# A change to a kernel

A Trainium2 kernel in raw Bass. Each change is traced through the code before it is run; then its result is given, and at the end why.

## The inputs

The reference program's inputs, by name, type and shape:

~~~text
dense_ctx: float32 [512, 16]
ids: int32 [512, 39]
tbl_0: float32 [125000, 16]
tbl_1: float32 [125000, 16]
tbl_2: float32 [1250, 16]
tbl_3: float32 [1250, 16]
tbl_4: float32 [12500, 16]
tbl_5: float32 [1000, 16]
tbl_6: float32 [1250, 16]
tbl_7: float32 [125000, 16]
tbl_8: float32 [1000, 16]
tbl_9: float32 [1000, 16]
tbl_10: float32 [1000, 16]
tbl_11: float32 [1250, 16]
tbl_12: float32 [1250, 16]
tbl_13: float32 [1250, 16]
tbl_14: float32 [1250, 16]
tbl_15: float32 [1250, 16]
tbl_16: float32 [12500, 16]
tbl_17: float32 [1000, 16]
tbl_18: float32 [12500, 16]
tbl_19: float32 [1000, 16]
tbl_20: float32 [1250, 16]
tbl_21: float32 [125000, 16]
tbl_22: float32 [125000, 16]
tbl_23: float32 [125000, 16]
tbl_24: float32 [1250, 16]
tbl_25: float32 [125000, 16]
tbl_26: float32 [125000, 16]
tbl_27: float32 [1000, 16]
tbl_28: float32 [125000, 16]
tbl_29: float32 [12500, 16]
tbl_30: float32 [12500, 16]
tbl_31: float32 [1000, 16]
tbl_32: float32 [1250, 16]
tbl_33: float32 [12500, 16]
tbl_34: float32 [12500, 16]
tbl_35: float32 [125000, 16]
tbl_36: float32 [1250, 16]
tbl_37: float32 [125000, 16]
tbl_38: float32 [1250, 16]
W_top1: float32 [400, 512]
b_top1: float32 [512]
W_top2: float32 [512, 256]
b_top2: float32 [256]
W_top3: float32 [256, 1]
L0_rec_W0: float32 [128, 1521]
L0_rec_b0: float32 [128]
L0_rec_W1: float32 [128, 4992]
L0_rec_b1: float32 [128]
L0_rec_W2: float32 [128, 4992]
L0_rec_b2: float32 [128]
~~~

## The kernel

This version passes the check below. Parts that the changes do not touch are left out, as marked.

~~~python
from contextlib import ExitStack
import concourse.bass as bass
from concourse import mybir
F32 = mybir.dt.float32
F32R = mybir.dt.float32r
I32 = mybir.dt.int32
ALU = mybir.AluOpType
ACT = mybir.ActivationFunctionType
AX = mybir.AxisListType
P = 128
BATCH, FIELDS, DIM, HID = 512, 39, 16, 128
CTX = 16
TOP1, TOP2 = 512, 256
TILE_B = P // DIM
TILES = 4
GROUP_B = TILE_B * TILES
GROUP_N = P * TILES
GROUPS = BATCH // GROUP_B
NT = GROUPS * TILES
QUARTERS = P // GROUP_B
PER_Q = -(-FIELDS // QUARTERS)
SHORT_Q = FIELDS - PER_Q * (QUARTERS - 1)
COLS = QUARTERS * PER_Q
REPS, CHUNKS = 3, 7
ROWS = REPS * FIELDS
LAST_ROWS = 2 * FIELDS
HALF = (FIELDS - 1) // 2
BANK_F = 4
BANKS = -(-FIELDS // BANK_F)
LAST_F = FIELDS - BANK_F * (BANKS - 1)
GRAM = FIELDS + 1
ACT_BANKS = (1, 2, 4, 5, 7, 8, 9)
DVE_BANKS = (0, 3, 6)
N_ACT, N_DVE = len(ACT_BANKS), len(DVE_BANKS)
ACT_RING, DVE_RING = 4, 2
RING = ACT_RING + DVE_RING
N_ACC = 2
BEGINS = DVE_BANKS[0:N_ACC]
PARTS = N_ACC * BANK_F + 1
DVE_ORDER = (("sum before", 8), ("scale", 0), ("sum before", 9), ("scale", 3), ("sum", 1), ("sum", 2),
             ("sum", 4), ("fold before", 0), ("scale", 6), ("sum", 5), ("sum", 7), ("sum", 6))
SEAM_ORDER = tuple(x for x in DVE_ORDER if x[0] != "fold before") + (("fold before", 0),)
SUM_ORDER = (1, 2, 4, 5, 7, 6, 8, 9)
N_SUM = len(SUM_ORDER)
GRAM_AT = 3
GRAM_COPY_AT = 4
GATHERS_OF_TILE = (2, 4, 4, 0)
LAYER0_SLOTS = ((0, GRAM_AT), (0, 9), (1, 4), (1, 8), (2, 4), (2, 9), (3, 4))
HIGH_SLOT = (3, 4)
FIRST_LAYER0_SLOTS = ((1, 8), (2, 0), (2, 2), (2, 5), (2, 8), (3, 1), (3, 4))
SECOND_LAYER0_SLOTS = ((0, 9), (1, 4), (1, 8), (2, 2), (2, 6), (2, 9), (3, 4))
FIRST_DIMS_SLOT = (1, 4)
NEXT_DIMS = 3
AGAIN_Q = 2
ROWS_D = FIELDS + AGAIN_Q * PER_Q
STORES = QUARTERS + AGAIN_Q
# ... lines 57 to 59 left out
LOW_AT = 4
Z0_TILE = 1
DIMS_SLOT = (0, 2)
Z0_HIGH_SLOT = (2, 7)
WARM = 24
DIMS_TURN = 7
EARLY = 4
THREE = (4, 5)
TWICE = (4,)
STACKED = CHUNKS - 1
SPLIT = THREE + (STACKED,)
ACT_HIGH = {5: (1, 7), 6: (1, 9)}
FIRST_SPLIT = 2
PLAIN = 8
SPLIT_RING = 4
CTX_AT = (0, 32, 64)
CTX_ROWS = CTX_AT[2] + CTX
H1_AT, H2_AT = 0, TOP1 // P
CTX_TURN_SLOT, CTX_COPY_SLOT = (1, 1), (1, 2)
def fields_of(m):
    return BANK_F if m < BANKS - 1 else LAST_F
def tower(nc, dense_ctx, ids, table, bases, W_top1, b_top1, W_top2, b_top2, W_top3,
          W0, b0, W1, b1, W2, b2, out):
    ctx = ExitStack()
    with ctx:
        def sb(name, shape, dt=F32):
            return ctx.enter_context(nc.sbuf_tensor(name, shape, dt))
        def pb(name):
            return ctx.enter_context(nc.psum_tensor(name, [P, 512], F32))
        def sem(name):
            return ctx.enter_context(nc.semaphore(name))
# ... lines 91 to 105 left out
        w0t = sb("w0t", [ROWS, CHUNKS, HID])
        w1h = sb("w1h", [P, FIELDS * HID], F32R)
        w1l = sb("w1l", [P, FIELDS * HID], F32R)
        w2t = sb("w2t", [P, FIELDS, HID])
        b1c = sb("b1c", [P, HID])
        acc = [sb(f"acc{u}", [P, HID, PARTS]) for u in range(2)]
        x2 = [sb(f"x2_{u}", [P, HID]) for u in range(2)]
        bdiag = [sb(f"bdiag{u}", [P, TILE_B, GRAM]) for u in range(2)]
        spare = [sb(f"spare{i}", [P, BATCH], F32R) for i in range(8)]
        ctx_wide = sb("ctx_wide", [P, TOP1], F32R)
        ctx_tall = sb("ctx_tall", [P, BATCH], F32R)
        gram = sb("gram", [P, GRAM, BATCH])
        z0 = sb("z0", [P, BATCH])
        x1s = sb("x1s", [P, GROUP_B, DIM])
        b0c = sb("b0c", [P, 1])
        b2c = sb("b2c", [P, 1])
        b2s = sb("b2s", [P, 1])
        wt3 = sb("wt3", [P, TOP2 // P])
        bt1 = sb("bt1", [P, TOP1 // P])
        bt2 = sb("bt2", [P, TOP2 // P])
        dctx = sb("dctx", [P, BATCH // P, CTX_ROWS])
        yrow = x0r[0:1, :]
        flat = gram[:, :, :].rearrange("p c b -> p (c b)")
        w1raw = flat[:, 0:FIELDS * HID]
        w0raw = flat[:, 10240:10240 + FIELDS * FIELDS]
        w0sym = flat[:, 12288:12288 + CHUNKS * ROWS]
        pairs = late[0:ROWS, :].rearrange("p (c n) -> p c n", c=CHUNKS)
        wt1 = late[:, 0:3 * TOP1].rearrange("p (c n) -> p c n", c=3)
        wt2 = late[:, 3 * TOP1:3 * TOP1 + TOP1 // P * TOP2].rearrange("p (c n) -> p c n", n=TOP2)
        wt1c = late[0:CTX_ROWS, 5 * GROUP_N:6 * GROUP_N]
        wt1h, wt1l = spare[0:3], spare[3:6]
        z1_at, z2_at = (slice(k * BATCH, (k + 1) * BATCH) for k in range(SPLIT_RING - 2, SPLIT_RING))
        zh = [spare[6][:, :], w1h[:, z1_at], w1h[:, z2_at]]
        zl = [spare[7][:, :], w1l[:, z1_at], w1l[:, z2_at]]
        h1 = [gram[:, H1_AT + c, :] for c in range(TOP1 // P)]
        h2 = [gram[:, H2_AT + c, :] for c in range(TOP2 // P)]
        ctx_w = ctx_wide[0:CTX_ROWS, :]
        ctx_x = ctx_tall[0:CTX_ROWS, :]
        w0h = ctx_wide[:, :].rearrange("p (i h) -> p i h", h=HID)
        w0l = ctx_tall[:, :].rearrange("p (i h) -> p i h", h=HID)
        pair_h = [spare[2 * i] for i in range(len(SPLIT))]
        pair_l = [spare[2 * i + 1] for i in range(len(SPLIT))]
        low_tmp = pair_l[-1]
        shifted = [flat[:, 13312 + i * TILES * ROWS:13312 + (i + 1) * TILES * ROWS].rearrange("p (t r) -> p t r", t=TILES)
                   for i in range(4)]
        w2h, w2l = w1h, w1l
        gram_h = [b[:, :] for b in x1h] + [w1h[:, i * BATCH:(i + 1) * BATCH] for i in range(SPLIT_RING - 2)]
        gram_l = [b[:, :] for b in x1l] + [w1l[:, i * BATCH:(i + 1) * BATCH] for i in range(SPLIT_RING - 2)]
        x0d = nc.dram_tensor("x0_scratch", [2, ROWS_D, GROUP_N], F32, kind="Internal").ap()
        yb = [pb(f"yb{i}") for i in range(RING)]
        ya, yd = yb[0:ACT_RING], yb[ACT_RING:RING]
        p0 = pb("p0")
        pq = pb("pq")
        ids_in = sem("ids_in")
        ids_rest = sem("ids_rest")
        idx_ready = sem("idx_ready")
        gathered = [sem(f"gathered{u}") for u in range(2)]
        embq_ready = sem("embq_ready")
        embt_in = sem("embt_in")
        w0_in = sem("w0_in")
        w1_in = sem("w1_in")
        w2_in = [sem(f"w2_in{h}") for h in range(len(W2_PIECES) - 1)]
        w2_turned = sem("w2_turned")
        w2_back = sem("w2_back")
        shifted_ready = sem("shifted_ready")
        shifted_turned = sem("shifted_turned")
        small_in = sem("small_in")
        b1_in = sem("b1_in")
        dense_in = sem("dense_in")
        consts = sem("consts")
        w0_sym = sem("w0_sym")
# ... lines 177 to 193 left out
        w0_stacked = sem("w0_stacked")
        pair_high = sem("pair_high")
        pair_high_by_pool = sem("pair_high_by_pool")
        pair_low = sem("pair_low")
        pair_stacked = sem("pair_stacked")
        x1h_ready = sem("x1h_ready")
        x1l_ready = sem("x1l_ready")
        z0_ready = sem("z0_ready")
        bank_ready = sem("bank_ready")
        act_scaled = sem("act_scaled")
        dve_scaled = sem("dve_scaled")
        summed = sem("summed")
        x2_ready = sem("x2_ready")
        bdiag_ready = sem("bdiag_ready")
        gram_done = sem("gram_done")
        gram_copied = sem("gram_copied")
        w2_high = sem("w2_high")
        w2_low = sem("w2_low")
        gram_high = sem("gram_high")
        gram_low = sem("gram_low")
        gram_used = sem("gram_used")
        z2_done = sem("z2_done")
        late_clear = sem("late_clear")
        dense_split = sem("dense_split")
        ctx_in = sem("ctx_in")
        ctx_turned = sem("ctx_turned")
        ctx_high = sem("ctx_high")
        ctx_low = sem("ctx_low")
        z0_part = sem("z0_part")
        z_high = sem("z_high")
        z_low = sem("z_low")
        z1_low = sem("z1_low")
        z2_low = sem("z2_low")
        bias_ready = sem("bias_ready")
        h1_done = sem("h1_done")
        h1_ready = sem("h1_ready")
        h2_done = sem("h2_done")
        h2_ready = sem("h2_ready")
        y_done = sem("y_done")
        y_ready = sem("y_ready")
        y_out = sem("y_out")
        def y_bank(t, m):
            if m in ACT_BANKS:
                return ya[(t * N_ACT + ACT_BANKS.index(m)) % ACT_RING]
            return yd[(t * N_DVE + DVE_BANKS.index(m)) % DVE_RING]
        def sums_by(T, m):
            return T * N_SUM + SUM_ORDER.index(m) + 1
        ACT_SPLIT = tuple(c for c in SPLIT if c in ACT_HIGH)
        POOL_SPLIT = tuple(c for c in SPLIT if c not in ACT_HIGH)
        def highs(g, c):
            by = ACT_SPLIT if c in ACT_SPLIT else POOL_SPLIT
            return (g - FIRST_SPLIT) * len(by) + by.index(c) + 1
        def lows(g, c):
            return (g - FIRST_SPLIT) * len(SPLIT) + SPLIT.index(c) + 1
        def at_least(T, n):
            return not isinstance(T, int) or T >= n
        W_BANKS = -(-FIELDS // 4)
        W0_BANKS = -(-CHUNKS // 4)
        TURNS = W0_BANKS + W_BANKS + W2_FIRST
        def w2_columns(b0, b1):
            return slice(4 * b0 * HID, min(4 * b1, FIELDS) * HID)
        def w2_piece(b):
            return sum(b >= cut for cut in W2_PIECES[1:])
        def w2_before(T, m):
            return sum(slot < (T, m) for slot in W2_SLOTS)
        def split_weights(b):
            j = PLAIN + 4 * b
            return j * HID, min(j + 4, FIELDS) * HID
        W2_SPLITS = -(-(FIELDS - PLAIN) // 4)
        w2flat = w2t[:, :, :].rearrange("p j h -> p (j h)")
        def samples(eng, g, u, quarters):
            for h in quarters:
                eng.dma_start(embt[u * GROUP_B:(u + 1) * GROUP_B, :, h * PER_Q:(h + 1) * PER_Q],
                              embq[u][h * GROUP_B:(h + 1) * GROUP_B, :, :]).then_inc(embt_in, 16)
        def columns(eng, dst, u, done, tiles):
            for t in tiles:
                b = u * GROUP_B + t * TILE_B
                eng.dma_start(dst[:, t, :], embt[b:b + TILE_B, :, :]).then_inc(done, 16)
        block = ctx.enter_context(nc.Block())
        @block.sync
        def _(sp):
# ... lines 275 to 279 left out
            sp.dma_start(w2flat[:, w], W2[:, w]).then_inc(w2_in[0], 16)
            with nc.allow_non_contiguous_dma(reason="a few bias columns"):
                sp.dma_start(wt3[:, :], W_top3.rearrange("(c p) n -> p (c n)", p=P)).then_inc(small_in, 16)
                sp.dma_start(bt1[:, :], b_top1.rearrange("(c p) -> p c", p=P)).then_inc(small_in, 16)
                sp.dma_start(bt2[:, :], b_top2.rearrange("(c p) -> p c", p=P)).then_inc(small_in, 16)
            def store_rows(g, u):
                if at_least(g, 3):
                    sp.wait_ge(pairs_ready, (g - 1) * CHUNKS)
                    sp.sem_inc(sp_waited, 1)
                for k in range(STORES):
                    q = k % QUARTERS
                    n = PER_Q if q < QUARTERS - 1 else SHORT_Q
                    row = q * PER_Q + k // QUARTERS * FIELDS
                    first = x0d[u, row:row + n, :]
                    dst = bass.AP(first.tensor, first.offset, [[DIM, GROUP_B], [GROUP_N, n], [1, DIM]])
                    sp.dma_start(dst, emb[u][q * GROUP_B:(q + 1) * GROUP_B, 0:n, :]).then_inc(x0d_out, 16)
            def load_rows(g, u):
                sp.wait_ge(x0d_out, g * (16 * STORES))
                sp.sem_inc(sp_waited, 1)
                sp.wait_ge(pairs_ready, g * CHUNKS)
                first = x0d[u, 0:FIELDS, :]
                sp.dma_start(x0r[0:ROWS, :], bass.AP(first.tensor, first.offset, [[0, REPS], [GROUP_N, FIELDS], [1, GROUP_N]])
                             ).then_inc(x0r_in, 16)
            def stack_pairs(g):
                i = SPLIT.index(STACKED)
                sp.wait_ge(pair_low, lows(g, STACKED))
                sp.dma_start(pair_h[i][LAST_ROWS:ROWS, :].bitcast(F32), pair_h[i][0:FIELDS, :].bitcast(F32)).then_inc(pair_stacked, 16)
                sp.dma_start(pair_l[i][LAST_ROWS:ROWS, :].bitcast(F32), pair_h[i][FIELDS:LAST_ROWS, :].bitcast(F32)).then_inc(pair_stacked, 16)
            def stack_weights():
                i = SPLIT.index(STACKED)
                sp.wait_ge(w0_low, len(SPLIT))
                sp.dma_start(w0h[LAST_ROWS:ROWS, i, :].bitcast(F32), low_tmp[0:FIELDS, 0:HID].bitcast(F32)).then_inc(w0_stacked, 16)
                sp.dma_start(w0l[LAST_ROWS:ROWS, i, :].bitcast(F32), low_tmp[FIELDS:LAST_ROWS, 0:HID].bitcast(F32)).then_inc(w0_stacked, 16)
            def load_rolled(g, u):
                for h, (c0, c1) in enumerate(((0, EARLY), (EARLY, CHUNKS))):
                    if h == 1 and at_least(g, FIRST_SPLIT + 1):
                        stack_pairs(g - 1)
                    sp.wait_ge(l0_done if h == 1 else l0_early, g)
                    for q in range(REPS):
                        n = c1 - c0 - (1 if q == REPS - 1 and c1 == CHUNKS else 0)
                        first = x0d[u, c0 + CHUNKS * q:c0 + CHUNKS * q + FIELDS, :]
                        row = first.ap[0][0]
                        src = bass.AP(first.tensor, first.offset, [[row, FIELDS], [row, n], [1, GROUP_N]])
                        sp.dma_start(pairs[q * FIELDS:(q + 1) * FIELDS, c0:c0 + n, :], src).then_inc(rolled_in[h], 16)
            def load_w2(h):
                w = w2_columns(W2_PIECES[h], W2_PIECES[h + 1])
                sp.dma_start(w2flat[:, w], W2[:, w]).then_inc(w2_in[h], 16)
            def prepare(g, u):
                sp.wait_ge(embq_ready, g + 1)
                samples(sp, g, u, range(QUARTERS))
                store_rows(g, u)
                load_rows(g, u)
                load_rolled(g, u)
# ... lines 333 to 368 left out
            sp.wait_ge(l0_done, GROUPS)
            sp.dma_start(wt1, W_top1[0:3 * P, :].rearrange("(c p) n -> p c n", p=P)).then_inc(dense_in, 16)
            sp.wait_ge(late_clear, 1)
            for at in CTX_AT:
                sp.dma_start(wt1c[at:at + CTX, :], W_top1[3 * P:3 * P + CTX, :]).then_inc(dense_in, 16)
            sp.dma_start(wt2, W_top2.rearrange("(c p) n -> p c n", p=P)).then_inc(dense_in, 16)
            sp.wait_ge(y_ready, 1)
            sp.dma_start(out.rearrange("b n -> n b"), yrow).then_inc(y_out, 16)
            sp.wait_ge(y_out, 16)
        @block.gpsimd
        def _(pool):
            def rows_of(g, u):
                pool.tensor_tensor(idx[u][:, 0:SHORT_Q], ids_all[:, g, 0:SHORT_Q] if isinstance(g, int) else
                                   ids_all[:, bass.ds(g, 1), 0:SHORT_Q].rearrange("p g i -> p (g i)"),
                                   base[:, 0:SHORT_Q], ALU.add).then_inc(idx_ready, 1)
                n = (QUARTERS - 1) * GROUP_B
                pool.tensor_tensor(idx[u][0:n, SHORT_Q:PER_Q], ids_all[0:n, g, SHORT_Q:PER_Q] if isinstance(g, int) else
                                   ids_all[0:n, bass.ds(g, 1), SHORT_Q:PER_Q].rearrange("p g i -> p (g i)"),
                                   base[0:n, SHORT_Q:PER_Q], ALU.add).then_inc(idx_ready, 1)
            def gather(u, i):
                n = P if i < SHORT_Q else (QUARTERS - 1) * GROUP_B
                pool.indirect_dma_start(emb[u][0:n, i, :], None, table[:, :],
                                        bass.IndirectOffsetOnAxis(idx[u][0:n, i:i + 1], 0)).then_inc(gathered[u], 16)
# ... lines 392 to 426 left out
            def spread(g, t, u):
                T = g * TILES + t
                if t == 0:
                    pool.wait_ge(x0t_in[u], (g + 2 - u) * (8 * TILES))
                if at_least(T, 2):
                    pool.wait_ge(gram_done, T - 1)
                pool.tensor_tensor(bdiag[t % 2][:, :, 0:FIELDS],
                                   mask[:, :, None].to_broadcast([P, TILE_B, FIELDS]),
                                   x0t[u][:, t, None, 0:FIELDS].to_broadcast([P, TILE_B, FIELDS]),
                                   ALU.mult).then_inc(bdiag_ready, 1)
            def sum_dims(g, u):
                steps = DIM.bit_length() - 1
                pool.wait_ge(x1l_ready, g + 1)
                pool.tensor_tensor(x1s[:, :, :], x1h[u][:, :].bitcast(F32).rearrange("p (b d) -> p b d", d=DIM),
                                   x1l[u][:, :].bitcast(F32).rearrange("p (b d) -> p b d", d=DIM), ALU.add).then_inc(z0_part, 1)
                for k in range(1, steps):
                    n = DIM >> k
                    pool.wait_ge(z0_part, g * steps + k)
                    pool.tensor_tensor(x1s[:, :, 0:n], x1s[:, :, 0:n], x1s[:, :, n:2 * n], ALU.add).then_inc(z0_part, 1)
                pool.wait_ge(z0_part, (g + 1) * steps)
                pool.tensor_tensor(z0[:, bass.ds(g * GROUP_B, GROUP_B)], x1s[:, :, 0], x1s[:, :, 1], ALU.add).then_inc(z0_ready, 1)
            def pair_chunk(g, c):
                rows = ROWS if c < CHUNKS - 1 else LAST_ROWS
                if c == 0:
                    pool.wait_ge(x0r_in, g * 16)
                if c in (0, EARLY):
                    pool.wait_ge(rolled_in[c // EARLY], g * (16 * REPS))
                if c in TWICE and at_least(g, FIRST_SPLIT):
                    pool.tensor_tensor(pair_h[SPLIT.index(c)][0:rows, :], pairs[0:rows, c, :], x0r[0:rows, :],
                                       ALU.mult).then_inc(pair_high_by_pool, 1)
                    pool.wait_ge(pair_high_by_pool, highs(g, c))
                pool.tensor_tensor(pairs[0:rows, c, :], pairs[0:rows, c, :], x0r[0:rows, :],
                                   ALU.mult).then_inc(pairs_ready, 1)
            def low_weights():
                for i, c in enumerate(SPLIT):
                    rows = ROWS if c < CHUNKS - 1 else LAST_ROWS
                    dst = w0l[0:rows, i, :] if c != STACKED else low_tmp[0:rows, 0:HID]
                    pool.wait_ge(w0_high, i + 1)
                    pool.tensor_tensor(dst, w0t[0:rows, c, :], w0h[0:rows, i, :].bitcast(F32), ALU.subtract).then_inc(w0_low, 1)
            def low_pairs(g, c):
                if not at_least(g, FIRST_SPLIT):
                    return
                rows = ROWS if c < CHUNKS - 1 else LAST_ROWS
                h, l = pair_h[SPLIT.index(c)], pair_l[SPLIT.index(c)]
                if c in TWICE:
                    pool.wait_ge(pairs_ready, g * CHUNKS + c + 1)
                else:
                    pool.wait_ge(pair_high, highs(g, c))
                pool.tensor_tensor(l[0:rows, :], pairs[0:rows, c, :], h[0:rows, :].bitcast(F32),
                                   ALU.subtract).then_inc(pair_low, 1)
            def period(g, u, after):
                todo = list(range(PER_Q)) if after > 2 else []
# ... lines 479 to 514 left out
            def split_dense(t):
                if t == 0:
                    pool.wait_ge(dense_in, 16 * 5)
                    for c in range(3):
                        pool.tensor_copy(wt1h[c][:, :], wt1[:, c, :]).then_inc(dense_split, 1)
                if t == 1:
                    pool.wait_ge(dense_split, 3)
                    for c in range(3):
                        pool.tensor_tensor(wt1l[c][:, :], wt1[:, c, :], wt1h[c][:, :].bitcast(F32),
                                           ALU.subtract).then_inc(dense_split, 1)
                if t == 2:
                    low = slice(CTX_AT[2], CTX_AT[2] + CTX)
                    pool.wait_ge(late_clear, 1)
                    pool.tensor_copy(ctx_w[:, :], wt1c).then_inc(dense_split, 1)
                    pool.wait_ge(dense_split, 7)
                    pool.tensor_tensor(ctx_w[low, :], wt1c[low, :], ctx_w[low, :].bitcast(F32), ALU.subtract).then_inc(dense_split, 1)
                    pool.wait_ge(dense_split, 8)
            for t in range(TILES):
# ... lines 533 to 536 left out
            pool.wait_ge(z_high, 1)
            pool.tensor_tensor(zl[0], z0[:, :], zh[0].bitcast(F32), ALU.subtract).then_inc(z_low, 1)
        @block.scalar
        def _(act):
            act.dma_start(base[:, :], bases).then_inc(ids_in, 16)
            act.wait_ge(ids_in, 16 * 2)
            with nc.allow_non_contiguous_dma(reason="a few bias columns"):
                act.dma_start(b0c[:, :], b0.rearrange("(p n) -> p n", n=1)).then_inc(small_in, 16)
                act.dma_start(b2c[:, :], b2.rearrange("(p n) -> p n", n=1)).then_inc(small_in, 16)
            act.dma_start(b1c[:, :], b1.rearrange("(a h) -> a h", a=1).to_broadcast([P, HID])).then_inc(b1_in, 16)
            def copy_weights(n):
                act.wait_ge(w_turned, n + 1)
                if n < W0_BANKS:
                    for i in range(4 * n, min(4 * n + 4, CHUNKS)):
                        rows = ROWS if i < CHUNKS - 1 else LAST_ROWS
                        op = act.activation(w0t[0:rows, i, :], yb[n % RING][0:rows, (i % 4) * HID:(i % 4 + 1) * HID], ACT.Copy)
                    op.then_inc(w_hi, 1)
                else:
                    j = 4 * (n - W0_BANKS)
                    w = min(4, FIELDS - j) * HID
                    act.activation(w1h[:, j * HID:j * HID + w], yb[n % RING][:, 0:w], ACT.Copy).then_inc(w_hi, 1)
            def copy_fields():
                act.wait_ge(x0_turned, 1)
                act.activation(x0r[:, :], pq[0:ROWS, :], ACT.Copy).then_inc(x0r_ready, 1)
            def dims_outside(g, half_g, u):
                act.wait_ge(gathered[u], (half_g + 1) * (16 * PER_Q))
                if at_least(g, 2):
                    act.wait_ge(embt_in, (g - 1) * (16 * QUARTERS))
                act.activation(embq[u][:, :, :], emb[u][:, :, :].rearrange("p i d -> p d i"),
                               ACT.Copy).then_inc(embq_ready, 1)
            def three_times():
                act.wait_ge(x0a_in, 16 * TILES)
                act.activation(x0t3[:, :, :].rearrange("p t (r j) -> p t r j", r=REPS),
                               x0a[:, :, None, 0:FIELDS].to_broadcast([P, TILES, REPS, FIELDS]),
                               ACT.Copy).then_inc(x0t3_ready, 1)
            def shift_fields(c):
                reps = REPS if c < CHUNKS - 1 else REPS - 1
                first = x0t3[:, :, c:c + FIELDS]
                rows, tiles, cols = first.ap
                if c == 0:
                    act.wait_ge(x0t3_ready, 1)
                if c >= len(shifted):
                    act.wait_ge(shifted_turned, c - len(shifted) + 1)
                act.activation(shifted[c % len(shifted)][:, :, 0:reps * FIELDS].rearrange("p t (r j) -> p t r j", r=reps),
                               bass.AP(first.tensor, first.offset, [rows, tiles, [CHUNKS, reps], cols]),
                               ACT.Copy).then_inc(shifted_ready, 1)
            def copy_w2(b):
                w = w2_columns(b, b + 1)
                act.wait_ge(w2_turned, b - W2_FIRST + 1)
                act.activation(w2flat[:, w], pq[:, 0:w.stop - w.start], ACT.Copy).then_inc(w2_back, 1)
            def high_part(g, u):
                act.wait_ge(l0_done, g + 1)
                if at_least(g, 2):
                    act.wait_ge(bank_ready, (g - 1) * (TILES * BANKS))
                act.activation(x1h[u][:, :], p0[:, :], ACT.Identity, bias=b0c[:, :]).then_inc(x1h_ready, 1)
            def copy_gram(T):
                act.wait_ge(gram_done, T + 1)
                act.activation(gram[:, :, bass.ds(T * TILE_B, TILE_B)],
                               pq[:, 0:TILE_B * GRAM].rearrange("p (b c) -> p c b", c=GRAM),
                               ACT.Copy).then_inc(gram_copied, 1)
            def high_weights():
                for i, c in enumerate(SPLIT):
                    rows = ROWS if c < CHUNKS - 1 else LAST_ROWS
                    op = act.activation(w0h[0:rows, i, :], w0t[0:rows, c, :], ACT.Copy)
                    if c == STACKED:
                        op = act.activation(w0l[0:rows, i, :], w0t[0:rows, c, :], ACT.Copy)
                    op.then_inc(w0_high, 1)
            def high_pairs(g, c):
                rows = ROWS if c < CHUNKS - 1 else LAST_ROWS
                act.wait_ge(pairs_ready, g * CHUNKS + c + 1)
                act.activation(pair_h[SPLIT.index(c)][0:rows, :], pairs[0:rows, c, :], ACT.Copy).then_inc(pair_high, 1)
            def scale(g, t, u, m):
                T = g * TILES + t
                if t == 0 and m == ACT_BANKS[0]:
                    act.wait_ge(x0t_in[u], (g + 2 - u) * (8 * TILES))
                act.wait_ge(bank_ready, T * BANKS + m + 1)
                y = y_bank(t, m)
                for i in range(fields_of(m)):
                    j = BANK_F * m + i
                    part = y[:, i * HID:(i + 1) * HID]
                    op = act.activation(part, part, ACT.Copy, scale=x0t[u][:, t, j:j + 1])
                op.then_inc(act_scaled, 1)
            def period(g, half_g, u, more):
                for t in range(TILES):
                    T = g * TILES + t
                    for m in range(BANKS):
# ... lines 623 to 635 left out
                        if more == 0 and (t, m) == CTX_COPY_SLOT:
                            act.wait_ge(ctx_turned, 1)
                            act.activation(ctx_x[:, :], p0[0:CTX_ROWS, :], ACT.Copy).then_inc(ctx_high, 1)
                        if more == 0 and (t, m) == Z0_HIGH_SLOT:
                            act.wait_ge(z0_ready, GROUPS)
                            act.activation(zh[0], z0[:, :], ACT.Copy).then_inc(z_high, 1)
                        if m == GRAM_COPY_AT and at_least(T, 2):
                            copy_gram(T - 2)
# ... lines 644 to 660 left out
            act.wait_ge(small_in, 16 * 5)
            act.activation(b2s[:, :], b2c[:, :], ACT.Copy, scale=float(DIM)).then_inc(bias_ready, 1)
            act.wait_ge(b1_in, 16)
            for u in range(2):
                act.activation(acc[u][:, :, PARTS - 1], b1c[:, :], ACT.Copy).then_inc(bias_ready, 1)
            high_weights()
            high_part(0, 0)
            period(0, 0, 0, 2)
            period(1, 0, 1, 2)
            for it in range(1, GROUPS // 2 - 1):
                period(it * 2, it, 0, 2)
                period(it * 2 + 1, it, 1, 2)
            period(GROUPS - 2, GROUPS // 2 - 1, 0, 1)
            period(GROUPS - 1, GROUPS // 2 - 1, 1, 0)
            def w2_high_part(b):
                lo, hi = split_weights(b)
                if b == 0:
                    act.wait_ge(bank_ready, NT * BANKS)
                act.activation(w2h[:, lo:hi], w2flat[:, lo:hi], ACT.Copy).then_inc(w2_high, 1)
            def gram_high_part(i):
                r = i % SPLIT_RING
                if i == 0:
                    act.wait_ge(gram_copied, NT)
                if i >= SPLIT_RING:
                    act.wait_ge(gram_used, i - SPLIT_RING + 1)
                act.activation(gram_h[r], gram[:, PLAIN + i, :], ACT.Copy).then_inc(gram_high, 1)
            copy_gram(NT - 2)
            for b in range(W2_SPLITS // 2):
                w2_high_part(b)
            copy_gram(NT - 1)
            for i in range(FIELDS - PLAIN):
                gram_high_part(i)
                if 1 <= i <= W2_SPLITS - W2_SPLITS // 2:
                    w2_high_part(W2_SPLITS // 2 + i - 1)
                if i == 2 * SPLIT_RING:
                    act.activation(zh[1], gram[:, FIELDS, :], ACT.Copy).then_inc(z_high, 1)
            act.wait_ge(z2_done, 1)
            act.activation(zh[2], p0[:, :], ACT.Identity, bias=b2s[:, :]).then_inc(z_high, 1)
            for c in range(TOP1 // P):
                act.wait_ge(h1_done, c + 1)
                act.activation(h1[c], yb[c][:, :], ACT.Relu, bias=bt1[:, c:c + 1]).then_inc(h1_ready, 1)
            for c in range(TOP2 // P):
                act.wait_ge(h2_done, c + 1)
                act.activation(h2[c], yd[c][:, :], ACT.Relu, bias=bt2[:, c:c + 1]).then_inc(h2_ready, 1)
            act.wait_ge(y_done, 1)
            act.activation(yrow, p0[0:1, :], ACT.Copy).then_inc(y_ready, 1)
        @block.vector
        def _(dve):
            dve.wait_ge(w0_in, 16)
            step = FIELDS + 1
            def cut(at, n):
                return w0raw[:, at:at + step * (n - 1) + 1:step]
            for s in range(HALF + 1):
                at = (s % CHUNKS) * ROWS + (s // CHUNKS) * FIELDS
                n = FIELDS - s
                if s == 0:
                    dve.tensor_copy(w0sym[:, at:at + FIELDS], cut(0, FIELDS)).then_inc(w0_sym, 1)
                else:
                    dve.tensor_tensor(w0sym[:, at:at + n], cut(s, n), cut(FIELDS * s, n), ALU.add).then_inc(w0_sym, 1)
                    dve.tensor_tensor(w0sym[:, at + n:at + FIELDS], cut(step * n + s - FIELDS, s),
                                      cut(step * n + FIELDS * (s - FIELDS), s), ALU.add).then_inc(w0_sym, 1)
            def low_weights(n):
                j = 4 * ((n - W0_BANKS) % W_BANKS)
                w = min(4, FIELDS - j) * HID
                dve.wait_ge(w_turned, n + 1)
                if n >= W0_BANKS + W_BANKS:
                    dve.tensor_copy(w2flat[:, j * HID:j * HID + w], yb[n % RING][:, 0:w]).then_inc(w_lo, 1)
                    return
                dve.wait_ge(w_hi, n + 1)
                dve.tensor_tensor(w1l[:, j * HID:j * HID + w], yb[n % RING][:, 0:w],
                                  w1h[:, j * HID:j * HID + w].bitcast(F32), ALU.subtract).then_inc(w_lo, 1)
            def low_part(g, u):
                dve.wait_ge(x1h_ready, g + 1)
                dve.scalar_tensor_tensor(out=x1l[u][:, :], in0=p0[:, :], scalar=b0c[:, :],
                                         in1=x1h[u][:, :].bitcast(F32), op0=ALU.add,
                                         op1=ALU.subtract).then_inc(x1l_ready, 1)
            def parts(y, n):
                return y[:, 0:n * HID].rearrange("p (j h) -> p h j", h=HID)
            def scale(g, t, u, m):
                T = g * TILES + t
# ... lines 741 to 755 left out
            def add_bank(T, t, m):
# ... lines 757 to 767 left out
                part = acc[t % 2][:, :, at:at + n]
                dve.tensor_tensor(part, part, parts(y_bank(t, m), n), ALU.add).then_inc(summed, 1)
            def fold(T, t):
                dve.wait_ge(summed, (T + 1) * N_SUM)
                if at_least(T, 2):
                    dve.wait_ge(gram_done, T - 1)
                dve.tensor_reduce(x2[t % 2][:, :], acc[t % 2][:, :, :], AX.X, ALU.add).then_inc(x2_ready, 1)
            def period(g, u, more):
                for t in range(TILES):
                    T = g * TILES + t
                    for kind, m in SEAM_ORDER if t == TILES - 1 and more else DVE_ORDER:
# ... lines 779 to 789 left out
                        if not more and t == 1 and (kind, m) == ("sum", LOW_AT):
                            low = slice(CTX_AT[1], CTX_AT[1] + CTX)
                            dve.wait_ge(ctx_high, 1)
                            dve.tensor_tensor(ctx_x[low, :], p0[low, :], ctx_x[low, :].bitcast(F32),
                                              ALU.subtract).then_inc(ctx_low, 1)
            for n in range(W0_BANKS, TURNS):
                low_weights(n)
            dve.wait_ge(x0r_ready, 1)
            for c in range(CHUNKS):
                rows = ROWS if c < CHUNKS - 1 else LAST_ROWS
                dve.wait_ge(shifted_turned, c + 1)
                dve.tensor_tensor(pairs[0:rows, c, :], yb[(TURNS + c) % RING][0:rows, :], x0r[0:rows, :],
                                  ALU.mult).then_inc(pairs_ready, 1)
            low_part(0, 0)
            dve.wait_ge(bias_ready, 3)
            period(0, 0, True)
            period(1, 1, True)
            with dve.Fori(1, GROUPS // 2 - 1) as it:
                period(it * 2, 0, True)
                period(it * 2 + 1, 1, True)
            period(GROUPS - 2, 0, True)
            period(GROUPS - 1, 1, False)
            for kind, m in DVE_ORDER:
                if kind == "sum before":
                    add_bank(NT - 1, TILES - 1, m)
            fold(NT - 1, TILES - 1)
            def w2_low_part(b):
                lo, hi = split_weights(b)
                dve.wait_ge(w2_high, b + 1)
                dve.tensor_tensor(w2l[:, lo:hi], w2flat[:, lo:hi], w2h[:, lo:hi].bitcast(F32),
                                  ALU.subtract).then_inc(w2_low, 1)
            for b in range(W2_SPLITS // 2):
                w2_low_part(b)
            for i in range(FIELDS - PLAIN):
                r = i % SPLIT_RING
                if i >= SPLIT_RING:
                    dve.wait_ge(gram_used, i - SPLIT_RING + 1)
                dve.wait_ge(gram_high, i + 1)
                dve.tensor_tensor(gram_l[r], gram[:, PLAIN + i, :], gram_h[r].bitcast(F32),
                                  ALU.subtract).then_inc(gram_low, 1)
                if 1 <= i <= W2_SPLITS - W2_SPLITS // 2:
                    w2_low_part(W2_SPLITS // 2 + i - 1)
                if i == 3 * SPLIT_RING:
                    dve.wait_ge(z_high, 2)
                    dve.tensor_tensor(zl[1], gram[:, FIELDS, :], zh[1].bitcast(F32), ALU.subtract).then_inc(z1_low, 1)
            dve.wait_ge(z_high, 3)
            dve.scalar_tensor_tensor(out=zl[2], in0=p0[:, :], scalar=b2s[:, :], in1=zh[2].bitcast(F32),
                                     op0=ALU.add, op1=ALU.subtract).then_inc(z2_low, 1)
        @block.tensor
        def _(pe):
            pe.wait_ge(consts, 9)
            pe.wait_ge(w0_sym, 2 * HALF + 1)
            def wait_bank(n):
                if n < W0_BANKS + RING:
                    if n >= RING:
                        pe.wait_ge(w_hi, n - RING + 1)
                else:
                    pe.wait_ge(w_lo, n - RING - W0_BANKS + 1)
            def turn_weights(n):
                if n >= RING:
                    wait_bank(n)
                if n == W0_BANKS:
                    pe.wait_ge(w1_in, 16)
                if n == W0_BANKS + W_BANKS:
                    pe.wait_ge(w2_in[0], 16)
                if n < W0_BANKS:
                    for i in range(4 * n, min(4 * n + 4, CHUNKS)):
                        rows = ROWS if i < CHUNKS - 1 else LAST_ROWS
                        op = pe.transpose(yb[n % RING][0:rows, (i % 4) * HID:(i % 4 + 1) * HID],
                                          w0sym[:, i * ROWS:i * ROWS + rows], ident[:, :])
                else:
                    raw = w1raw if n < W0_BANKS + W_BANKS else w2flat
                    j0 = 4 * ((n - W0_BANKS) % W_BANKS)
                    for j in range(j0, min(j0 + 4, FIELDS)):
                        op = pe.transpose(yb[n % RING][:, (j - j0) * HID:(j - j0 + 1) * HID],
                                          raw[:, j * HID:(j + 1) * HID], ident[:, :])
                op.then_inc(w_turned, 1)
            def turn_fields():
                pe.wait_ge(x0t3_ready, 1)
                for t in range(TILES):
                    op = pe.transpose(pq[0:ROWS, t * P:(t + 1) * P], x0t3[:, t, :], ident[:, :])
                op.then_inc(x0_turned, 1)
            def turn_shifted(c):
                rows = ROWS if c < CHUNKS - 1 else LAST_ROWS
                y = yb[(TURNS + c) % RING]
                pe.wait_ge(shifted_ready, c + 1)
                if c < RING:
                    pe.wait_ge(w_lo, TURNS + c - RING - W0_BANKS + 1)
                else:
                    pe.wait_ge(pairs_ready, c - RING + 1)
                for t in range(TILES):
                    op = pe.transpose(y[0:rows, t * P:(t + 1) * P], shifted[c % len(shifted)][:, t, 0:rows], ident[:, :])
                op.then_inc(shifted_turned, 1)
            def turn_w2(T, m, b):
                pe.wait_ge(w2_in[w2_piece(b)], 16)
                if b > W2_FIRST:
                    pe.wait_ge(w2_back, b - W2_FIRST)
                for j in range(4 * b, min(4 * b + 4, FIELDS)):
                    op = pe.transpose(pq[:, (j % 4) * HID:(j % 4 + 1) * HID], w2t[:, j, :], ident[:, :])
                op.then_inc(w2_turned, 1)
            def layer0(g, c):
# ... lines 891 to 894 left out
                if c in SPLIT and at_least(g, FIRST_SPLIT):
# ... lines 896 to 903 left out
                    if c == STACKED:
                        pe.wait_ge(pair_stacked, (g - FIRST_SPLIT + 1) * (16 * 2))
                        pe.matmul(p0[:, :], wh, h, start=False, stop=False)
                        op = pe.matmul(p0[:, :], wl, l, start=False, stop=True)
                    else:
                        if c in ACT_SPLIT:
                            pe.wait_ge(pair_high, highs(g, c))
                        else:
                            pe.wait_ge(pair_high_by_pool, highs(g, c))
                        pe.matmul(p0[:, :], wh, h, start=False, stop=False)
                        pe.matmul(p0[:, :], wl, h, start=False, stop=False)
                        pe.wait_ge(pair_low, lows(g, c))
                        op = pe.matmul(p0[:, :], wh, l, start=False, stop=False)
                else:
                    pe.wait_ge(pairs_ready, g * CHUNKS + c + 1)
# ... lines 919 to 924 left out
            def gram_product(T, p):
                pe.wait_ge(x2_ready, T + 1)
                pe.wait_ge(bdiag_ready, T + 1)
                if at_least(T, 1):
                    pe.wait_ge(gram_copied, T)
                pe.matmul(pq[:, 0:TILE_B * GRAM], x2[p][:, :], bdiag[p][:, :, :].rearrange("p b c -> p (b c)"),
                          start=True, stop=True).then_inc(gram_done, 1)
            def bank_free(T, m):
                if m in BEGINS:
                    pe.wait_ge(dve_scaled, T * N_DVE + BEGINS.index(m) + 1)
                else:
                    pe.wait_ge(summed, sums_by(T, m))
            def layer1_bank(g, t, u, m, low=None):
                T = g * TILES + t
# ... lines 939 to 946 left out
                at = BANK_F * m * HID
                cols = slice(t * P, (t + 1) * P)
                hi, lo = x1h[u][:, cols], x1l[u][:, cols]
                pe.matmul(y[:, 0:w], hi, w1h[:, at:at + w], start=True, stop=False)
                pe.matmul(y[:, 0:w], hi, w1l[:, at:at + w], start=False, stop=False)
                if low is not None:
                    pe.wait_ge(x1l_ready, low)
                pe.matmul(y[:, 0:w], lo, w1h[:, at:at + w], start=False,
                          stop=True).then_inc(bank_ready, 1)
            def period(g, u, more):
                pe.wait_ge(x1h_ready, g + 1)
                for t in range(TILES):
                    T = g * TILES + t
                    for m in range(BANKS):
# ... lines 961 to 971 left out
                        if (t, m) == CTX_TURN_SLOT and more == 0:
                            pe.wait_ge(ctx_in, 16 * 3)
                            pe.wait_ge(x1l_ready, GROUPS)
                            for c in range(BATCH // P):
                                op = pe.transpose(p0[0:CTX_ROWS, c * P:(c + 1) * P], dctx[:, c, :], ident[:, :])
                            op.then_inc(ctx_turned, 1)
# ... lines 978 to 1001 left out
            def layer2_plain(h):
                cols = slice(h * BATCH // 2, (h + 1) * BATCH // 2)
                for j in range(PLAIN):
                    pe.matmul(p0[:, cols], w2t[:, j, :], gram[:, j, cols], start=(h == 0 and j == 0), stop=False)
            pe.wait_ge(ctx_low, 1)
            pe.wait_ge(gram_copied, NT // 2)
            layer2_plain(0)
            def first_terms(c):
                cols = slice(c * P, (c + 1) * P)
                pe.matmul(yb[c][:, :], wt1h[0][:, cols], zh[0], start=True, stop=False)
                pe.matmul(yb[c][:, :], wt1l[0][:, cols], zh[0], start=False, stop=False)
                pe.matmul(yb[c][:, :], wt1h[0][:, cols], zl[0], start=False, stop=False)
                pe.matmul(yb[c][:, :], ctx_w[:, cols], ctx_x[:, :], start=False, stop=False)
            pe.wait_ge(z_high, 1)
            pe.wait_ge(z_low, 1)
            pe.wait_ge(dense_split, 8)
            pe.wait_ge(summed, NT * N_SUM)
            first_terms(0)
            gram_product(NT - 1, 1)
            for c in range(1, TOP1 // P):
                first_terms(c)
            pe.wait_ge(gram_copied, NT)
            layer2_plain(1)
            for i in range(FIELDS - PLAIN):
                r, j = i % SPLIT_RING, PLAIN + i
                w = slice(j * HID, (j + 1) * HID)
                pe.wait_ge(w2_high, i // 4 + 1)
                pe.wait_ge(gram_high, i + 1)
                pe.matmul(p0[:, :], w2h[:, w], gram_h[r], start=False, stop=False)
                pe.wait_ge(w2_low, i // 4 + 1)
                pe.matmul(p0[:, :], w2l[:, w], gram_h[r], start=False, stop=False)
                pe.wait_ge(gram_low, i + 1)
                op = pe.matmul(p0[:, :], w2h[:, w], gram_l[r], start=False, stop=(j == FIELDS - 1))
                op.then_inc(z2_done if j == FIELDS - 1 else gram_used, 1)
            pe.wait_ge(z_high, 2)
            pe.wait_ge(z1_low, 1)
            for c in range(TOP1 // P):
                cols = slice(c * P, (c + 1) * P)
                pe.matmul(yb[c][:, :], wt1h[1][:, cols], zh[1], start=False, stop=False)
                pe.matmul(yb[c][:, :], wt1l[1][:, cols], zh[1], start=False, stop=False)
                pe.matmul(yb[c][:, :], wt1h[1][:, cols], zl[1], start=False, stop=False)
            pe.wait_ge(z_high, 3)
            for c in range(TOP1 // P):
                cols = slice(c * P, (c + 1) * P)
                pe.matmul(yb[c][:, :], wt1h[2][:, cols], zh[2], start=False, stop=False)
                pe.matmul(yb[c][:, :], wt1l[2][:, cols], zh[2], start=False, stop=False)
            pe.wait_ge(z2_low, 1)
            pe.wait_ge(dense_in, 16 * 5)
            for c in range(TOP1 // P):
                pe.matmul(yb[c][:, :], wt1h[2][:, c * P:(c + 1) * P], zl[2], start=False,
                          stop=True).then_inc(h1_done, 1)
            for c in range(TOP1 // P):
                pe.wait_ge(h1_ready, c + 1)
                for o in range(TOP2 // P):
                    op = pe.matmul(yd[o][:, :], wt2[:, c, o * P:(o + 1) * P], h1[c],
                                   start=(c == 0), stop=(c == TOP1 // P - 1))
                    if c == TOP1 // P - 1:
                        op.then_inc(h2_done, 1)
            for c in range(TOP2 // P):
                pe.wait_ge(h2_ready, c + 1)
                op = pe.matmul(p0[0:1, :], wt3[:, c:c + 1], h2[c], start=(c == 0), stop=(c == TOP2 // P - 1))
            op.then_inc(y_done, 1)
_REST = ["W_top1", "b_top1", "W_top2", "b_top2", "W_top3", "L0_rec_W0", "L0_rec_b0",
         "L0_rec_W1", "L0_rec_b1", "L0_rec_W2", "L0_rec_b2"]
def kernel(**inputs):
    import numpy as _np
    import concourse.bacc as _bacc
    from concourse import mybir as _mybir
    from concourse.bass_utils import run_bass_kernel_spmd as _run
    nc = _bacc.Bacc("TRN2", target_bir_lowering=False, num_devices=1,
                     dynamic_dma_scratch_size=8192)
    arrays, aps = {}, {}
    tables = [_np.asarray(inputs[f"tbl_{j}"]) for j in range(FIELDS)]
    begins = [0]
    for t in tables[:-1]:
        begins.append(begins[-1] + t.shape[0])
    begins += [0] * (COLS - FIELDS)
    laid = {"table": _np.concatenate(tables, axis=0),
            "bases": _np.repeat(_np.array(begins, _np.int32).reshape(QUARTERS, PER_Q), GROUP_B, axis=0)}
    given = _np.asarray(inputs["ids"])
    ids = _np.zeros((BATCH, COLS), given.dtype)
    ids[:, :FIELDS] = given
    laid["ids"] = ids.reshape(GROUPS, GROUP_B, QUARTERS, PER_Q).transpose(2, 1, 0, 3).reshape(P, GROUPS, PER_Q)
    for name in ["dense_ctx", "ids", "table", "bases"] + _REST:
        a = _np.ascontiguousarray(laid[name] if name in laid else inputs[name])
        arrays[f"in_{name}_dram"] = a
        aps[name] = nc.dram_tensor(f"in_{name}_dram", a.shape, _mybir.dt.from_np(a.dtype),
                                   kind="ExternalInput").ap()
    out = nc.dram_tensor("out_0_dram", (BATCH, 1), _mybir.dt.float32, kind="ExternalOutput").ap()
    tower(nc, aps["dense_ctx"], aps["ids"], aps["table"], aps["bases"], *[aps[n] for n in _REST], out)
    r = _run(nc, [arrays], core_ids=[0])
    return r.results[0]["out_0_dram"]
~~~

## The check

Each version is built for the chip and then run in the instruction-level simulator with its race detector on. The run must end, and the outputs must be finite and agree with the reference within bounds. A version can fail by a data race, a semaphore race, a deadlock, NaN or inf, wrong values, a read of memory that it has not written, or a refusal by the build. The simulator fills memory that was never written with NaN and refuses most reads of bytes that still belong to an earlier tile.

## Change 1, to the kernel above

~~~diff
--- before.py
+++ after.py
@@ -138,6 +138,9 @@
         zh = [spare[6][:, :], w1h[:, z1_at], w1h[:, z2_at]]
         zl = [spare[7][:, :], w1l[:, z1_at], w1l[:, z2_at]]
         h1 = [gram[:, H1_AT + c, :] for c in range(TOP1 // P)]
+        h1h, h1l = ([w[:, (SPLIT_RING + c) * BATCH:(SPLIT_RING + c + 1) * BATCH] for c in range(TOP1 // P)]
+                    for w in (w1h, w1l))
+        wt2h, wt2l = (w[:, 0:TOP1 // P * TOP2].rearrange("p (c n) -> p c n", n=TOP2) for w in (w1h, w1l))
         h2 = [gram[:, H2_AT + c, :] for c in range(TOP2 // P)]
         ctx_w = ctx_wide[0:CTX_ROWS, :]
         ctx_x = ctx_tall[0:CTX_ROWS, :]
@@ -226,7 +229,12 @@
         z2_low = sem("z2_low")
         bias_ready = sem("bias_ready")
         h1_done = sem("h1_done")
-        h1_ready = sem("h1_ready")
+        h1_high = sem("h1_high")
+        h1_whole = sem("h1_whole")
+        h1_last = sem("h1_last")
+        h1_low = sem("h1_low")
+        wt2_high = sem("wt2_high")
+        wt2_low = sem("wt2_low")
         h2_done = sem("h2_done")
         h2_ready = sem("h2_ready")
         y_done = sem("y_done")
@@ -696,9 +704,15 @@
                     act.activation(zh[1], gram[:, FIELDS, :], ACT.Copy).then_inc(z_high, 1)
             act.wait_ge(z2_done, 1)
             act.activation(zh[2], p0[:, :], ACT.Identity, bias=b2s[:, :]).then_inc(z_high, 1)
+            act.wait_ge(dense_in, 16 * 5)
+            for i in range(2):
+                half = slice(2 * i, 2 * i + 2)
+                act.activation(wt2h[:, half, :], wt2[:, half, :], ACT.Copy).then_inc(wt2_high, 1)
             for c in range(TOP1 // P):
                 act.wait_ge(h1_done, c + 1)
-                act.activation(h1[c], yb[c][:, :], ACT.Relu, bias=bt1[:, c:c + 1]).then_inc(h1_ready, 1)
+                act.activation(h1h[c], yb[c][:, :], ACT.Relu, bias=bt1[:, c:c + 1]).then_inc(h1_high, 1)
+            c = TOP1 // P - 1
+            act.activation(h1[c], yb[c][:, :], ACT.Relu, bias=bt1[:, c:c + 1]).then_inc(h1_last, 1)
             for c in range(TOP2 // P):
                 act.wait_ge(h2_done, c + 1)
                 act.activation(h2[c], yd[c][:, :], ACT.Relu, bias=bt2[:, c:c + 1]).then_inc(h2_ready, 1)
@@ -835,6 +849,20 @@
             dve.wait_ge(z_high, 3)
             dve.scalar_tensor_tensor(out=zl[2], in0=p0[:, :], scalar=b2s[:, :], in1=zh[2].bitcast(F32),
                                      op0=ALU.add, op1=ALU.subtract).then_inc(z2_low, 1)
+            for i in range(2):
+                half = slice(2 * i, 2 * i + 2)
+                dve.wait_ge(wt2_high, i + 1)
+                dve.tensor_tensor(wt2l[:, half, :], wt2[:, half, :], wt2h[:, half, :].bitcast(F32),
+                                  ALU.subtract).then_inc(wt2_low, 1)
+            for c in range(TOP1 // P):
+                if c < TOP1 // P - 1:
+                    dve.wait_ge(h1_done, c + 1)
+                    dve.tensor_scalar(h1[c], yb[c][:, :], bt1[:, c:c + 1], 0.0, ALU.add, ALU.max).then_inc(h1_whole, 1)
+                    dve.wait_ge(h1_whole, c + 1)
+                else:
+                    dve.wait_ge(h1_last, 1)
+                dve.wait_ge(h1_high, c + 1)
+                dve.tensor_tensor(h1l[c], h1[c], h1h[c].bitcast(F32), ALU.subtract).then_inc(h1_low, 1)
         @block.tensor
         def _(pe):
             pe.wait_ge(consts, 9)
@@ -1050,13 +1078,20 @@
             for c in range(TOP1 // P):
                 pe.matmul(yb[c][:, :], wt1h[2][:, c * P:(c + 1) * P], zl[2], start=False,
                           stop=True).then_inc(h1_done, 1)
+            pe.wait_ge(wt2_high, 2)
+            pe.wait_ge(wt2_low, 2)
             for c in range(TOP1 // P):
-                pe.wait_ge(h1_ready, c + 1)
+                pe.wait_ge(h1_high, c + 1)
                 for o in range(TOP2 // P):
-                    op = pe.matmul(yd[o][:, :], wt2[:, c, o * P:(o + 1) * P], h1[c],
-                                   start=(c == 0), stop=(c == TOP1 // P - 1))
-                    if c == TOP1 // P - 1:
-                        op.then_inc(h2_done, 1)
+                    cols = slice(o * P, (o + 1) * P)
+                    pe.matmul(yd[o][:, :], wt2h[:, c, cols], h1h[c], start=(c == 0), stop=False)
+                    pe.matmul(yd[o][:, :], wt2l[:, c, cols], h1h[c], start=False, stop=False)
+            for o in range(TOP2 // P):
+                for c in range(TOP1 // P):
+                    pe.wait_ge(h1_low, c + 1)
+                    op = pe.matmul(yd[o][:, :], wt2h[:, c, o * P:(o + 1) * P], h1l[c],
+                                   start=False, stop=(c == TOP1 // P - 1))
+                op.then_inc(h2_done, 1)
             for c in range(TOP2 // P):
                 pe.wait_ge(h2_ready, c + 1)
                 op = pe.matmul(p0[0:1, :], wt3[:, c:c + 1], h2[c], start=(c == 0), stop=(c == TOP2 // P - 1))
~~~

### Trace

1. Hunks in order.
- Hunk 1: new views. `h1h[c]`, `h1l[c]` are columns (4+c)·512 to (5+c)·512 of `w1h`, `w1l`; `wt2h`, `wt2l` are columns 0:1024 of the same tensors, shaped [128, 4, 256].
- Hunk 2: `h1_ready` goes; `h1_high`, `h1_whole`, `h1_last`, `h1_low`, `wt2_high`, `wt2_low` come.
- Hunk 3, ScalarE: waits `dense_in` 80, copies `wt2` into `wt2h` in two halves; the Relu of `yb[c]` now writes `h1h[c]`; an extra Relu of `yb[3]` writes `h1[3]`.
- Hunk 4, VectorE: `wt2l` halves; a `tensor_scalar` reads `yb[c]` into `h1[c]` for c = 0, 1, 2; `h1l[c]` for c = 0 to 3.
- Hunk 5, TensorE: the second top layer into `yd[0]`, `yd[1]` becomes three products per pair (c, o); `h2_done` moves.

2. Layout of the views. `w1h` has 39·128 = 4992 columns. `h1h` takes 2048:2560, 2560:3072, 3072:3584, 3584:4096. `zh[1]` is 1024:1536 and `zh[2]` is 1536:2048, since `z1_at, z2_at` use k = 2, 3. `wt2h` is 0:1024. All ranges are disjoint and end below 4992, and `w1l` mirrors them.

3. Do the writes to `wt2h` and `wt2l` overrun earlier readers? Columns 0:1024 held `gram_h[2]`, `gram_h[3]` and `gram_l[2]`, `gram_l[3]`. TensorE reads them in the loop i = 0 to 30, whose last matmul (i = 30, r = 2) increments `z2_done`. The Trainium skill, TensorE: Matmul & The Clock Gate, states that matmuls start and finish in program order, so `z2_done` covers all of them. ScalarE has `act.wait_ge(z2_done, 1)` two lines above the copy. VectorE read `gram_h[r]` with increments of `gram_low`, and TensorE waited `gram_low` 31 before that last matmul. VectorE writes `wt2l` after `dve.wait_ge(wt2_high, i + 1)`, which follows `z2_done` through ScalarE. The old contents are dead before either write.

4. Is `wt2` loaded? The sync queue increments `dense_in` five times by 16: `wt1`, three `wt1c`, `wt2`. `act.wait_ge(dense_in, 16 * 5)` is the full total of 80, met only when all five have landed. VectorE reads `wt2` behind `wt2_high`, hence behind the same wait.

5. Do `h1h` and `h1l` overrun `w2h`, `w2l`? Columns 2048:4096 held fields j = 16 to 31, read by TensorE before `z2_done`. ScalarE writes `h1h[c]` after `z2_done` and `h1_done`. VectorE's reads of `w2h` in `w2_low_part` incremented `w2_low`, and TensorE waited for i // 4 + 1 = 8 at i = 30, all of `W2_SPLITS` = 8. `h1l[c]` is written behind `h1_high`. No earlier reader remains.

6. Who reads `yb[c]` after the first top layer? TensorE ends each bank with `stop=True).then_inc(h1_done, 1)`, so `h1_done` counts 1 to 4 for `yb[0]` to `yb[3]`.
ScalarE, c = 0: `act.wait_ge(h1_done, c + 1)` with value 1, then the Relu reads `yb[0][:, :]`, all 128 partitions and 512 columns, and increments `h1_high` to 1.
VectorE, c = 0: `dve.wait_ge(h1_done, c + 1)` with value 1, then `dve.tensor_scalar(h1[c], yb[c][:, :], ...)` reads the same whole bank and increments `h1_whole` to 1.
Does anything order these two reads? VectorE's earlier waits on ScalarE are `z_high` 3 and `wt2_high` 1 and 2, all incremented by instructions that ScalarE issues before the Relu of `yb[0]`. The line `dve.wait_ge(h1_high, c + 1)` stands after the `tensor_scalar`, guarding only the subtraction. In the other direction, ScalarE's waits in this stretch are `z2_done`, `dense_in`, `h1_done` and `h2_done`; it never waits on `h1_whole`. `h1_done` 1 itself depends on `z2_low`, which VectorE increments before the new code. Both reads are released by one increment and neither waits for the other.

7. Later trips. For c = 1 VectorE has passed `h1_high` ≥ 1, which covers ScalarE's read of `yb[0]` only; its read of `yb[1]` needs `h1_done` 2, and ScalarE's read of `yb[1]` increments `h1_high` to 2, waited for afterwards. For c = 2 the pattern repeats with `h1_done` 3 and `h1_high` 3. For c = 3 VectorE takes the branch `dve.wait_ge(h1_last, 1)` and does not read PSUM; both reads of `yb[3]` are ScalarE's. Three banks have unordered readers on two engines.

8. Is read against read a fault? The Trainium skill, PSUM — Partial Sum Buffer, states that any two different engines accessing one bank and quadrant at once raise a collision error, a ScalarE read with a VectorE read included, and that colliding readers get wrong data. `yb[c]` is one 2 KiB bank of [128, 512] fp32, and both engines cover all four quadrants. Elsewhere the kernel separates such pairs: `dve.wait_ge(z_high, 3)` precedes VectorE's read of `p0`, after ScalarE's read of it. For `yb[0]` to `yb[2]` the matching wait comes one instruction too late. This is a PSUM bank conflict, first on `yb[0]`.

9. The writes to `h1[c]` = `gram[:, c, :]`. TensorE last read `gram[:, 0:8, :]` in `layer2_plain(1)`, before the matmuls that increment `h1_done`. VectorE rereads `h1[c]` after `dve.wait_ge(h1_whole, c + 1)`, or after `h1_last` for c = 3, so the same-engine read follows a completed write. `bt1` reaches VectorE behind `small_in` 80, which ScalarE waited for before any `z_high` increment that VectorE then waits on.

10. TensorE's groups in `yd`. `yd[0]` = `yb[4]`, `yd[1]` = `yb[5]`, separate banks. Each gets `start=True` once, at c = 0 on the `wt2h`·`h1h` product, then 7 more products in the first loop and 4 in the second, with `stop` at c = 3. The terms are high·high, low·high and high·low. Waits are `wt2_high` 2, `wt2_low` 2, `h1_high` 1 to 4, `h1_low` 1 to 4. `h2_done` goes to 1 after `yd[0]` and 2 after `yd[1]`, matching ScalarE's waits; ScalarE reads `yb[4]` while TensorE writes `yb[5]`.

11. Counts and cycles. Each new semaphore has one incrementing engine: `wt2_high` 2, `h1_high` 4, `h1_last` 1 from ScalarE; `wt2_low` 2, `h1_whole` 3, `h1_low` 4 from VectorE. Every wait is within those totals. ScalarE's new increments depend only on TensorE work issued before TensorE's new waits, so no cycle forms. The removed `h1_ready` wait is replaced by `h1_high` and `h1_low`.

12. Operands. The `tensor_scalar` has one PSUM tensor input and an fp32 pointer scalar from SBUF, which is within the limit of one PSUM input. The new matmuls take float32r on both sides with 512 moving columns, one bank. Five more semaphores leave the count under the 256 on the core, of which some are reserved. The left-out parts (add_bank, layer0, layer1_bank, period, scale) hold no lines of this change and are not relied on.

13. Weighing. Space, counts, accumulation flags and SBUF reuse all close on printed lines. The one fault is the pair of unordered reads of `yb[0]`, `yb[1]`, `yb[2]` by ScalarE and VectorE, whose missing order holds on every schedule. The forecast is a PSUM bank conflict on `yb[0]`, between the Relu into `h1h[0]` and the `tensor_scalar` into `h1[0]`, reported as a data race.

Verdict before the run: it fails with a data race (chance of passing: 9 in 100).

### Result

The version failed with a data race.

~~~text
PsumBankConflict: PSUM bank conflict (core 0): Activation READ(yb0) and the earlier DVE READ(yb0) both use PSUM bank 0, partitions 0-31, and nothing orders them: the earlier instruction is DVE instruction #890 and engine Activation is only synchronized with DVE instructions through #887.
Prior Instruction I-5000 : DVE TensorScalarPtr wait:S[h1_done]>=1 out=[dt.float32@gram_set:[[20480, 128], [1, 512]]] in=[dt.float32@yb0_set:[[512, 128], [1, 512]], dt.float32@bt1_set:[[4, 128], [1, 1]], 0] op0=AluOpType.add reverse0=False op1=AluOpType.max reverse1=False apply_transpose=False is_tensor_scalar_addr=False is_scalar_tensor_tensor=False is_tensor_tensor_scan=False negate_second_output=False  update:S[h1_whole]++1
Current Instruction I-3525 : ACT Activation wait:S[h1_done]>=1 out=[dt.float32r@w1h_set+2048:[[4992, 128], [1, 512]]] in=[dt.float32@yb0_set:[[512, 128], [1, 512]], dt.float32@bt1_set:[[4, 128], [1, 1]], 1, 0] func=ActivationFunctionType.Relu  update:S[h1_high]++1
~~~

## Trying a fix

Step 6 found this: the DVE TensorScalarPtr into `h1[0]` (#890) and the Activation Relu into `h1h[0]` both read `yb0` after `h1_done` >= 1. The repair must wait for `h1_high` before the `tensor_scalar`, which also mends `yb[1]` and `yb[2]` from step 7.

~~~diff
--- before.py
+++ after.py
@@ -858,4 +858,5 @@
                 if c < TOP1 // P - 1:
                     dve.wait_ge(h1_done, c + 1)
+                    dve.wait_ge(h1_high, c + 1)
                     dve.tensor_scalar(h1[c], yb[c][:, :], bt1[:, c:c + 1], 0.0, ALU.add, ALU.max).then_inc(h1_whole, 1)
                     dve.wait_ge(h1_whole, c + 1)
~~~

ScalarE increments `h1_high` to c + 1 with its read of `yb[c]`, so VectorE's read now follows it for c = 0, 1, 2. No cycle forms: ScalarE's Relus need only `h1_done`, and TensorE issues those matmuls before it waits on `wt2_low` or `h1_low`. No count or space total changes. The remaining risk is a later fault in the new split layer that the conflict hid; the trace's checks of ranges and groups make that unlikely. Chance of passing: 91 in 100.

The patched version passed the check.

The patched version passes, in the simulator and not on a chip. The run confirms that the wait before the read orders `yb[0]` to `yb[2]`. The patch cures the fault; VectorE's read can no longer overlap ScalarE's Relu of the same bank. In place of the added wait, a wait on `h1_whole` before those Relus would also order the reads; the two together would deadlock. In the forecast, "need only `h1_done`" is false: the Relus also queue behind `z2_done` and `dense_in`, which makes no cycle.

## Why change 1 failed

The rule that decides the case is in the message and in the Trainium skill, PSUM — Partial Sum Buffer: two engines may not use one bank and quadrant at the same time, even when both only read. Before the change ScalarE alone read `yb[c]` at this stage, so `h1_done` had one reader to release.

A chip could be harmed too (not run): by that page, reads that overlap in time raise a collision error and mostly return wrong data.

The trace in hindsight. Steps 6 and 8 decided it and hold: step 6 on the missing order, step 8 on the rule. Two wordings are wrong. In step 3 the `z2_done` wait stands five lines above the copy into `wt2h`, not two, and still before it. In step 11 `wt2_high` also depends on the sync queue through `dense_in`, not on TensorE work alone, which makes no cycle. The list in step 6 of VectorE's earlier waits on ScalarE is incomplete: `w2_high`, `gram_high` and others are missing, but ScalarE increments these too before the Relu of `yb[0]`, so the conclusion stands. The message confirms the bank and the pair named in step 13. The same fault on `yb[1]` and `yb[2]` (step 7) was not run to a report. The patched version keeps all the change's lines, and its pass agrees with steps 2 to 5 and 9 to 12 in the simulator only.

To carry over. When a change adds a second engine as a user, even only a reader, of a PSUM bank and quadrant, check that a wait, direct or through other engines, makes one access finish before the other starts, and that this wait stands before the access it guards. A shared wait on the matmul's semaphore orders neither reader against the other.
